# A change to a kernel

A Trainium2 kernel in raw Bass. Each change is traced through the code before it is run; then its result is given, and at the end why.

## The inputs

From the reference program:

~~~python
kernel_name = 'mk_recurrent_d1_jaxref_r8_9545c3'
~~~

The reference program's inputs, by name, type and shape:

~~~text
L0_attn_qkv: float32 [2, 1024, 256]
L0_attn_in_proj: float32 [768, 256]
L0_attn_in_proj_bias: float32 [768]
L0_attn_out_w: float32 [256, 256]
L0_attn_out_b: float32 [256]
L0_attn_alibi_slopes: float32 [16]
L0_ffn_w_norm: float32 [256]
L0_ffn_w_router: float32 [256, 32]
L0_ffn_w_gate: float32 [32, 256, 176]
L0_ffn_w_up: float32 [32, 256, 176]
L0_ffn_w_down: float32 [32, 176, 256]
L0_ffn_sw_gate: float32 [256, 704]
L0_ffn_sw_up: float32 [256, 704]
L0_ffn_sw_down: float32 [704, 256]
L0_ffn_w_shared_gate: float32 [256, 1]
~~~

## The kernel

This version passes the check below. Parts that the changes do not touch are left out, as marked.

~~~python
from contextlib import ExitStack
import concourse.bass as bass
from concourse import mybir
F32 = mybir.dt.float32
F32R = mybir.dt.float32r
BF16 = mybir.dt.bfloat16
I32 = mybir.dt.int32
U32 = mybir.dt.uint32
ALU = mybir.AluOpType
ACT = mybir.ActivationFunctionType
AX_X = mybir.AxisListType.X
P = 128
B, S, D = 2, 1024, 256
T = B * S
NT = T // P
NQ = S // P
KC = D // P
H = 16
DH = D // H
E, TOPK, F, CAP = 32, 4, 176, 128
# ... lines 21 to 24 left out
SCALE = float(DH) ** -0.5
FLOOR = 1e-10
# ... lines 27 to 30 left out
UNITS = B * H
SLOTS = 4
SPLIT_ROWS = 6 * DH
SHIFT = SPLIT_ROWS
ROWS = SHIFT + 3 + 12
BLK = 256
BROWS = 65
O_BANK, AUX = 5, 6
# ... lines 39 to 48 stand in the diff
P1_BANK = [0, 2, 0, 2, 0, 1, 0, 2]
P2_BANK = [4, 4, 4, 4, 3, 3, 3, 3]
P2_LATE = [4, 0, 4, 0, 3, 0, 3, 0]
def prob_offset(s):
    return 9 * P * s if s < NQ // 2 else P * (10 * (NQ - 1 - s) + 1)
# ... lines 54 to 76 left out
def build(nc, x, in_proj, in_b, out_w, out_b, slopes, w_norm, w_router, w_gate, w_up, w_down,
          sw_gate, sw_up, sw_down, w_sg, out):
    ctx = ExitStack()
    with ctx:
        def sb(name, shape, dt=F32):
            return ctx.enter_context(nc.sbuf_tensor(name, shape, dt))
        def sem(name):
            return ctx.enter_context(nc.semaphore(name))
        def dram(name, shape, dt=F32):
            return nc.dram_tensor(name, shape, dt, kind="Internal").ap()
        xf_rows = dram("xf_rows", (T, D + E))
        moe_rows = dram("moe_rows", (T + CAP, D))
        q_parts = dram("q_parts", (3, B * D, S), BF16)
        k_parts = dram("k_parts", (3, B * D, S), BF16)
        q_alibi = dram("q_alibi", (UNITS, 15, S), BF16)
        k_alibi = dram("k_alibi", (UNITS, 15, S), BF16)
        att_rows = dram("att_rows", (B * D, S))
        XN = sb("XN", [P, NT, D])
        STACKS = sb("STACKS", [P, 2 * SLOTS, S], BF16)
        stf = STACKS[:, :, :].rearrange("p a s -> p (a s)").bitcast(F32)
        XF = stf.rearrange("p (t d) -> p t d", d=D)
        XNT = sb("XNT", [P, KC, T])
        XFT = sb("XFT", [P, KC, T])
        SH = XNT[:, :, :].rearrange("p a (t d) -> p (a t) d", d=D)
        ATTS = XN[:, :, :].rearrange("p t d -> p (t d)").rearrange("p (a b s) -> p a b s", b=B, a=KC)
        PROJ = [stf[:, 512 * n:512 * (n + 1)] for n in (0, 1, 4, 5)]
        VS = sb("VS", [P, UNITS, NQ * DH])
        PB = sb("PB", [P, 2, 36 * P])
        pbf = PB[:, :, :].rearrange("p a n -> p (a n)")
        OH = pbf[:, 0:1024].bitcast(BF16).rearrange("p (t k e) -> p t k e", t=NT, k=TOPK)
        PROD = pbf[:, 3072:4096].bitcast(BF16).rearrange("p (t k e) -> p t k e", t=NT, k=TOPK)
# ... lines 108 to 129 left out
        RW = sb("RW", [P, KC, E + 1])
        B3 = sb("B3", [BROWS, 2 * D], BF16)
        BQK = sb("BQK", [P, 6])
        BQS = sb("BQS", [P, 6])
# ... lines 134 to 146 left out
        MV = sb("MV", [P, NT, 2])
        WNC = sb("WNC", [P, KC])
        ET = sb("ET", [P, 2, BLK])
        NRM = sb("NRM", [P, 6, NT])
        NR2 = sb("NR2", [P, 6, NT])
# ... lines 152 to 154 left out
        LE = pbf[:, 8448:8960].rearrange("p (t e) -> p t e", e=E)
        ZS = sb("ZS", [P, NT])
        ZR = sb("ZR", [P, NT])
        SGE = sb("SGE", [P, NT])
        SG = sb("SG", [P, NT])
        IO32 = sb("IO32", [P, E])
        IDXF = sb("IDXF", [P, NT, TOPK])
        PK = sb("PK", [P, NT, TOPK])
# ... lines 163 to 166 left out
        TABS = sb("TABS", [P, E * 2], I32)
        TS = sb("TS", [P, KC, B])
        VSUM = sb("VSUM", [P, KC, B])
        UL = sb("UL", [P, UNITS])
        NEGM = sb("NEGM", [P, 2, NQ])
        LSUM = sb("LSUM", [P, 2, NQ])
# ... lines 173 to 178 left out
        VH = sb("VH", [P, 2, NQ, 2 * DH])
        OEV = sb("OEV", [P, SLOTS, 2, P])
        SEL = OEV[:, :, :, :].rearrange("p r t q -> p (r t q)").rearrange("p (k c d) -> p k c d", k=8, c=4)
        XES = sb("XES", [P, 2 * (D + E) + KC * P])
        XE = XES[:, 0:2 * (D + E)].rearrange("p (r d) -> p r d", r=2)
        XET = XES[:, 2 * (D + E):].rearrange("p (c m) -> p c m", c=KC)
        IDX = sb("IDX", [P, SLOTS, 2], I32)
        RT = sb("RT", [P, BLK])
        HE = sb("HE", [FE, 2, CAP])
        HN = sb("HN", [CAP, F])
# ... lines 189 to 196 left out
        LG = hsf[:, 768:768 + NT * (E + 1)].rearrange("p (t e) -> p t e", e=E + 1)
        MB = RT[:, :].bitcast(BF16).rearrange("p (t e) -> p t e", e=E)
        QV = [pbf[:, o:o + 512] for o in (4096, 4608, 5120)] + [ET[:, :, :].rearrange("p a n -> p (a n)")]
        SPL = [t.bitcast(BF16).rearrange("p (a t) -> p a t", a=3)
               for t in (*(pbf[:, o:o + 768] for o in (5632, 6400, 7168)), XES[:, 0:768])]
        RING = len(SPL)
# ... lines 203 to 209 left out
        rw_loaded = sem("rw_loaded")
        row_loaded = sem("row_loaded")
# ... lines 212 to 217 left out
        dve_self = sem("dve_self")
        xn_ready = sem("xn_ready")
        xf_ready = sem("xf_ready")
        stat_ready = sem("stat_ready")
        router_scaled = sem("router_scaled")
        sqrt_ready = sem("sqrt_ready")
        pro_ready = [sem(f"pro_ready{b}") for b in range(8)]
        pro_free = [sem(f"pro_free{b}") for b in range(8)]
        qv_ready = sem("qv_ready")
        rest_ready = sem("rest_ready")
        second_ready = sem("second_ready")
        split_ready = sem("split_ready")
        split_stored = [sem(f"split_stored{r}") for r in range(4)]
        alibi_ready = sem("alibi_ready")
        slope_rows_ready = sem("slope_rows_ready")
        int_rows_ready = sem("int_rows_ready")
        alibi_stored = sem("alibi_stored")
        router_shifted = sem("router_shifted")
        router_exp = sem("router_exp")
        onehot_ready = sem("onehot_ready")
        probs_ready = sem("probs_ready")
# ... lines 239 to 241 left out
        xf_stored = sem("xf_stored")
        moe_started = sem("moe_started")
        tsum_ready = sem("tsum_ready")
# ... lines 245 to 282 left out
        att_loaded = [sem(f"att_loaded{b}") for b in range(B)]
        x_again = [sem(f"x_again{b}") for b in range(B)]
# ... lines 285 to 297 left out
        def bank(n):
            return PSB[:, n % 8, :]
# ... lines 300 to 314 left out
        def unit(it, k, per=1, add=0):
            return it * (SLOTS * per) + (per * k + add)
        def turn(it, k, n, per=1, add=0):
            return it * (SLOTS // n * per) + (per * (k // n) + add)
# ... lines 319 to 349 left out
        def _(sp):
            x_t = x.rearrange("b (t p) d -> p (b t) d", p=P)
            for g in range(4):
                sp.dma_start(XN[:, 4 * g:4 * g + 4, :], x_t[:, 4 * g:4 * g + 4, :]).then_inc(x_loaded[g], 16)
# ... lines 354 to 356 left out
            sp.dma_start(RW[:, :, 0:E], w_router.rearrange("(a p) e -> p a e", p=P)).then_inc(rw_loaded, 16)
            sp.dma_start(RW[:, :, E:E + 1], w_sg.rearrange("(a p) e -> p a e", p=P),
                         allow_slow_non_contiguous=True).then_inc(rw_loaded, 16)
            sp.dma_start(WNC[:, :], w_norm.rearrange("(c p) -> p c", p=P),
                         allow_slow_non_contiguous=True).then_inc(rw_loaded, 16)
            sp.dma_start(WN[:, :], w_norm.partition_broadcast(P)).then_inc(row_loaded, 16)
            sp.dma_start(BR[:, D:2 * D], out_b.rearrange("(a d) -> a d", a=1)).then_inc(row_loaded, 16)
            sp.dma_start(BR[:, 0:D], in_b[2 * D:3 * D].rearrange("(a d) -> a d", a=1)).then_inc(row_loaded, 16)
            sp.dma_start(BQK[:, :], in_b.rearrange("(m p) -> p m", p=P),
                         allow_slow_non_contiguous=True).then_inc(row_loaded, 16)
            for w, places in ((sw_gate, STAGE[0]), (sw_up, STAGE[1])):
                for r in range(SLOTS):
                    a, f0 = r // 2, r % 2 * (FS // 2)
                    sp.dma_start(places[r], w[a * P:(a + 1) * P, f0:f0 + FS // 2]).then_inc(sw_loaded, 16)
# ... lines 371 to 379 stand in the diff
                                    (ka, 0, 0), (ka, 2, 1), (qa, 1, 2), (qa, 3, 3)):
                    source = SROW if src is None else \
                        IROW[:, src:src + 1, :].broadcast_to([H, 3, S])
                    sp.dma_start(dst[:, :, r, :], source).then_inc(alibi_stored, 16)
                sp.dma_start(k_alibi[b * H:(b + 1) * H, 0:3], ONER.unsqueeze(1).broadcast_to([H, 3, S]))\
# ... lines 385 to 396 stand in the diff
                r0 = b * D + m % 2 * P
# ... lines 398 to 409 stand in the diff
                one = rows[:, bass.ds(u_head, DH), :]
                r = 0
                for first, parts, times in runs:
                    n = parts * times
                    src = one[first:first + parts]
                    if times > 1:
                        src = src.broadcast_to([n, DH, S])
                    sp.dma_start(t[r * DH:(r + n) * DH, :], src).then_inc(semaphore, 16)
# ... lines 418 to 420 left out
            def load_queries(u_head, u, slot):
                load_operand(QS[slot], q_parts, ((0, 3, 1), (0, 2, 1), (0, 1, 1)), q_alibi, u_head, u, stack_loaded[slot])
            def load_keys(u_head, u, slot):
                load_operand(KS[slot], k_parts, ((0, 1, 3), (1, 1, 2), (2, 1, 1)), k_alibi, u_head, u, stack_loaded[slot])
            def load_stack(u_head, u, slot):
                load_queries(u_head, u, slot)
                load_keys(u_head, u, slot)
            def load_expert(u, slot):
                sp.dma_start(WGU[slot][:, :, 0:F], w_gate[bass.ds(u, 1)].rearrange("o (a p) f -> p (o a) f", p=P))\
                    .then_inc(expert_loaded[slot], 16)
                sp.dma_start(WGU[slot][:, :, F:2 * F], w_up[bass.ds(u, 1)].rearrange("o (a p) f -> p (o a) f", p=P))\
                    .then_inc(expert_loaded[slot], 16)
                sp.dma_start(WD[slot][:, :, :], w_down[bass.ds(u, 1)].rearrange("o (a p) d -> p (o a) d", p=FE))\
# ... lines 434 to 449 stand in the diff
            sp.wait_ge(place_free, 4)
            for u in range(4):
                load_expert(u, u)
            for r in range(RING):
                sp.wait_ge(split_stored[r], 16 * len(range(r, 16, RING)))
            def phase(it, k):
                if k >= 1 and exists(it, k + 3):
                    hold(sp, p2_ready, unit(it, k, NQ))
                    load_stack(unit(it, k, DH, 3 * DH), unit(it, k, 1, 3), (k + 3) % SLOTS)
# ... lines 459 to 477 left out
            def store_heads(it, k):
                hold(sp, o_evacuated, unit(it, k, 1, 1))
                if isinstance(it, int) and k >= DIRECT:
                    d0 = (k - DIRECT) * DH
                    rows = ATTS[d0:d0 + DH, 1, 1, :].rearrange("d (t q) -> d t q", q=P)
                    if k == UNITS - 1:
                        for c in (0, 2):
                            sp.dma_start(rows[:, c:NQ - c:NQ - 1 - 2 * c, :], OEV[32 * c:32 * c + DH, k % SLOTS, :, :])\
                                .then_inc(last_rows[c], 16)
                        return
                else:
                    rows = att_rows[bass.ds(unit(it, k, DH), DH), :].rearrange("d (t q) -> d t q", q=P)
                for c in range(4):
                    sp.dma_start(rows[:, c:NQ - c:NQ - 1 - 2 * c, :], OEV[32 * c:32 * c + DH, k % SLOTS, :, :])\
# ... lines 492 to 495 left out
            def load_again(k):
                n = k - AGAIN[0]
                if n < 3:
                    heads = D // DH if n < 2 else DIRECT
                    for r in range(SLOTS):
                        sp.wait_ge(o_stored[r], 64 * (heads // SLOTS + 1))
                    sp.wait_ge(moe_started, 32)
# ... lines 503 to 508 left out
            def load_experts_sum():
# ... lines 510 to 512 left out
                moe_t = moe_rows[0:T].rearrange("(t p) d -> p t d", p=P)
# ... lines 514 to 529 left out
        def _(pe):
            def begin(n):
                if n >= 8:
                    pe.wait_ge(pro_free[n % 8], n // 8)
                return bank(n)
            pe.wait_ge(w_loaded, 32)
            pe.wait_ge(mask_ready, 5)
            for m in range(4):
                o = begin(W0 + m)
# ... lines 539 to 542 left out
                ins.then_inc(pro_ready[(W0 + m) % 8], 1)
            def transpose_rows(base, src_t, ready):
                for g in range(8):
                    o = begin(base + g)
                    pe.wait_ge(ready, 2 * g + 2)
                    for a in range(2):
                        for c in range(KC):
                            ins = pe.transpose(o[:, (2 * a + c) * P:(2 * a + c + 1) * P],
# ... lines 551 to 571 stand in the diff
                pe.matmul(o, LT[:, :], MB[:, :, :].rearrange("p t e -> p (t e)"), start=True, stop=False,
                          skip_group_check=True)
                for t in range(NT - 1):
                    ins = pe.matmul(o[:, (t + 1) * E:NT * E].rearrange("p (a e) -> p a e", e=E), ONEB[:, :],
                                    MB[:, t, :].unsqueeze(1).broadcast_to([P, NT - 1 - t, E]),
                                    start=False, stop=(t == NT - 2), skip_group_check=True)
                ins.then_inc(pro_ready[POS0 % 8], 1)
            def place_choices(g):
                o = bank(POS0)[:, 0:2 * E].rearrange("p (w e) -> p w e", w=2)
                pe.wait_ge(place_ready, g + 1)
                for n in range(16 * g, 16 * g + 16):
                    t, kk = n // TOPK, n % TOPK
                    ins = pe.matmul(o, PLACE[:, g % 2, n % 16, :], IDS[:, t, kk, :, :],
                                    start=(n == 0), stop=(n == NT * TOPK - 1))
                ins.then_inc(place_free, 1)
            def qk(b):
# ... lines 588 to 603 stand in the diff
                                 B3[:, first:first + D].unsqueeze(1).broadcast_to([BROWS, 2, D]),
# ... lines 605 to 610 stand in the diff
                    for c in range(KC):
                        pe.matmul(o[:, a * D:(a + 1) * D], XNT[:, c, t * P:(t + 1) * P],
                                  WIT[:, c, 2 * D:3 * D], start=(c == 0 and a == 0), stop=False,
# ... lines 614 to 620 stand in the diff
                                    start=(c == 0), stop=(c == KC - 1))
            ins.then_inc(pro_ready[U0 % 8], 1)
            pe.wait_ge(vsum_ready, KC)
            pe.wait_ge(const_ready, 6)
            for h in range(8):
                ins = pe.matmul(o[:, 64 + 4 * h:68 + 4 * h], SEL[:, h, :, :].rearrange("p c d -> p (c d)"),
                                VSUM[:, :, :].rearrange("p m b -> p (m b)"), start=True, stop=True)
            ins.then_inc(pro_ready[U0 % 8], 1)
            for b in range(8):
                pe.wait_ge(pro_free[b], PRO_TASKS // 8)
# ... lines 631 to 861 left out
        def _(act):
            def task(n):
                act.wait_ge(pro_ready[n % 8], n // 8 + 1)
                return bank(n)
            def evacuate(n, dst, src):
                act.activation(dst, src, ACT.Copy).then_inc(pro_free[n % 8], 1)
            act.wait_ge(stat_ready, 1)
            act.activation(NRM[:, 1, :], NRM[:, 0, :], ACT.Sqrt).then_inc(sqrt_ready, 1)
            act.wait_ge(stat_ready, 2)
            act.activation(NR2[:, 1, :], NR2[:, 0, :], ACT.Sqrt).then_inc(sqrt_ready, 1)
            act.preload_act_table_set("exp_and_others")
            for m in range(3):
                n = W0 + m
                evacuate(n, WIT[:, :, 2 * m * P:(2 * m + 2) * P].rearrange("p c (a m) -> p a c m", a=2),
                         task(n).rearrange("p (a c m) -> p a c m", a=2, c=KC))
            evacuate(W0 + 3, OWT[:, :, :].rearrange("p c (a m) -> p a c m", a=2),
                     task(W0 + 3).rearrange("p (a c m) -> p a c m", a=2, c=KC))
            def evacuate_rows(base, dst):
                for g in range(8):
                    n = base + g
# ... lines 882 to 888 stand in the diff
                act.activation(SGE[:, :], LG[:, :, E], ACT.Tanh, scale=0.5).then_inc(router_exp, 1)
            def second_part(i):
                act.wait_ge(rest_ready, i + 1)
                act.activation(SPL[i % RING][:, 1, :], QV[i % RING], ACT.Copy).then_inc(second_ready, 1)
            def qk(b):
                for j in range(8):
                    n, i, m = qk_task(b, j), 8 * b + j, j % 4
                    scale = SCALE if m < 2 else 1.0
                    o = task(n)
                    if i >= RING:
                        act.wait_ge(split_ready, i - RING + 1)
                        act.wait_ge(split_stored[i % RING], 16 * (i // RING))
# ... lines 901 to 913 stand in the diff
                evacuate(V0 + g, values_of(g), products_of(V0 + g))
            o = task(U0)
            for m in range(KC):
                act.activation(VSUM[:, m, :], o[:, B * m:B * m + B], ACT.Identity, bias=BQS[:, 4 + m:5 + m], scale=FLOOR)\
                    .then_inc(vsum_ready, 1)
            act.wait_ge(pro_ready[U0 % 8], U0 // 8 + 2)
            act.activation(UL[:, :].rearrange("p (b m h) -> p h m b", b=B, m=KC),
                           o[:, 64:64 + 32].rearrange("p (h m b) -> p h m b", h=8, b=B), ACT.Copy)\
                .then_inc(pro_free[U0 % 8], 1)
            def exp1(it, k, s):
# ... lines 924 to 929 left out
                act.activation(sc, sc, ACT.Exp, bias=NEGM[:, par, i:i + 1],
                               accum_out=LSUM[:, par, i:i + 1]).then_inc(exp1_done, 1)
# ... lines 932 to 952 left out
            def shared(it, k, task_):
# ... lines 954 to 957 left out
                else:
# ... lines 959 to 962 left out
                    act.activation(dst, o[:, 0:D], ACT.Copy, scale=SGB[:, which:which + 1]).then_inc(shared_out, 1)
            def weigh(it, k):
# ... lines 965 to 968 left out
                act.activation(YE[:, k % 2, :], o[:, 0:D], ACT.Copy,
                               scale=XE[:, k % 2, bass.ds(unit(it, k, 1, D), 1)]).then_inc(ye_ready, 1)
            def projected(g):
                act.wait_ge(fin_mm, g + 1)
                act.activation(PROJ[g], PSB[:, PROJECT_BANK[g], :], ACT.Copy, scale=0.5).then_inc(part_out, 1)
# ... lines 974 to 982 left out
            def turn_rows(it, k):
                o = aux_task(it, k, TR)
                act.activation(XET[:, :, :].rearrange("p c m -> p (c m)"), o[:, 0:D], ACT.Copy).then_inc(xet_ready, 1)
            def phase(it, k):
# ... lines 987 to 1023 left out
                if block:
                    tanh_gate(it, w, GU, CAP, F)
# ... lines 1026 to 1033 left out
            d0 = (UNITS - 1 - DIRECT) * DH
            rows = ATTS[d0:d0 + DH, 1, 1, :].rearrange("d (t q) -> d t q", q=P)
            for c in (1, 3):
                act.dma_start(rows[:, c:NQ - c:NQ - 1 - 2 * c, :], OEV[32 * c:32 * c + DH, (UNITS - 1) % SLOTS, :, :])\
                    .then_inc(last_rows[c], 16)
        @block.vector
        def _(dve):
            link = Link(dve, dve_self)
            def root(stats, n):
                dve.wait_ge(sqrt_ready, n)
                link(dve.reciprocal(stats[:, 2, :], stats[:, 1, :]))
                link(dve.tensor_tensor(stats[:, 3, :], stats[:, 2, :], stats[:, 2, :], ALU.mult))
                link(dve.tensor_tensor(stats[:, 4, :], stats[:, 3, :], stats[:, 0, :], ALU.mult))
                link(dve.tensor_scalar(stats[:, 3, :], stats[:, 4, :], -0.5, 1.5, ALU.mult, ALU.add))
                link(dve.tensor_tensor(stats[:, 5, :], stats[:, 3, :], stats[:, 2, :], ALU.mult))
            for t in range(NT):
                dve.wait_ge(x_loaded[t // 4], 16)
                ins = dve.bn_stats(BNS[:, t, :], XN[:, t, :])
# ... lines 1052 to 1056 left out
            for t in range(NT):
                ins = dve.bn_aggr(MV[:, t, :], BNS[:, t, :])
                ins.then_inc(dve_self, 1)
                link.n += 1
            dve.wait_ge(dve_self, link.n)
            dve.tensor_scalar(NRM[:, 0, :], MV[:, :, 1], LN_EPS, None, ALU.add).then_inc(stat_ready, 1)
            dve.wait_ge(stat_ready, 1)
# ... lines 1064 to 1069 stand in the diff
            link(dve.tensor_tensor(SLR[:, 0:1], SL[:, :], SLB[:, 0:1], ALU.subtract))
            link(dve.tensor_copy(SLB[:, 1:2], SLR[:, 0:1]))
            link(dve.tensor_tensor(SLR[:, 1:2], SLR[:, 0:1], SLB[:, 1:2], ALU.subtract))
            link(dve.tensor_copy(SLB[:, 2:3], SLR[:, 1:2]))
            link(dve.tensor_copy(SLP[:, :], SLB[:, :]))
            for p in range(3):
                ins = dve.tensor_scalar(SROW[:, p, :], ONER, SLP[:, p:p + 1], None, ALU.mult)
# ... lines 1077 to 1098 stand in the diff
                dve.tensor_tensor(LG[:, 8 * g:8 * g + 8, :], bank(n).rearrange("p (t e) -> p t e", e=64)[:, :, 0:E + 1],
                                  NR2[:, 5, 8 * g:8 * g + 8].unsqueeze(2).broadcast_to([P, 8, E + 1]), ALU.mult)\
                    .then_inc(pro_free[n % 8], 1)
            for n in (R0, R0 + 1):
                dve.wait_ge(pro_free[n % 8], n // 8 + 1)
            for t in range(NT):
                dve.max(V8[:, t, :], LG[:, t, 0:E]).then_inc(dve_self, 1)
                link.n += 1
            dve.wait_ge(dve_self, link.n)
            for t in range(NT):
                dve.max_index(I8[:, t, :], V8[:, t, :], LG[:, t, 0:E]).then_inc(dve_self, 1)
                link.n += 1
            dve.wait_ge(dve_self, link.n)
            link(dve.tensor_copy(IDXF[:, :, :], I8[:, :, 0:TOPK]))
            dve.wait_ge(const_ready, 5)
            for n in range(W0, W0 + 4):
                dve.wait_ge(pro_free[n % 8], 1)
            link(dve.tensor_tensor(OH, IO32[:, :].unsqueeze(1).unsqueeze(1).broadcast_to([P, NT, TOPK, E]),
                                   IDXF[:, :, :].unsqueeze(3).broadcast_to([P, NT, TOPK, E]), ALU.is_equal))
            link(dve.tensor_tensor(PROD[:, :, 0:2, :], OH[:, :, 0:2, :], OH[:, :, 2:4, :], ALU.add))
            dve.tensor_tensor(MB[:, :, :], PROD[:, :, 0, :], PROD[:, :, 1, :], ALU.add).then_inc(onehot_ready, 1)
            dve.tensor_tensor(LS0[:, :, :], LG[:, :, 0:E], V8[:, :, 0:1].broadcast_to([P, NT, E]), ALU.subtract)\
                .then_inc(router_shifted, 1)
            for t in range(NT):
# ... lines 1123 to 1133 stand in the diff
                for n in range(16 * g, 16 * g + 16):
# ... lines 1135 to 1148 stand in the diff
                dve.wait_ge(place_free, 4)
                link(dve.tensor_copy(DUMP[:, :], o[:, E:2 * E]))
                link(dve.scalar_tensor_tensor(out=TOK[:, :], in0=DUMP[:, :], scalar=float(P), in1=o[:, 0:E],
                                              op0=ALU.mult, op1=ALU.add))
                dve.tensor_scalar(table[:, :, 0], TOK[:, :], -1.0, 0.0, ALU.add, ALU.max).then_inc(pro_free[POS0 % 8], 1)
# ... lines 1154 to 1182 stand in the diff
                dve.wait_ge(pro_ready[n % 8], n // 8 + 1)
                dve.tensor_copy(values_of(g), products_of(n)).then_inc(pro_free[n % 8], 1)
            def row_max(it, k, s):
                i, par = step_tile(s), k % 2
                base = P1_BANK[s] * 512
# ... lines 1188 to 1190 left out
                dve.tensor_reduce(NEGM[:, par, i:i + 1], psf[:, base:base + (i + 1) * P], AX_X, ALU.max,
                                  negate=True).then_inc(max_ready, 1)
            def clamp(it, k, s):
                dve.wait_ge(exp2_done, unit(it, k, NQ, s + 1))
                p = PB[:, k % 2, prob_offset(s):prob_offset(s) + (s + 1) * P]
                dve.tensor_scalar(p, p, FLOOR, 0.0, ALU.subtract, ALU.max).then_inc(clamp_done, 1)
# ... lines 1197 to 1202 left out
            def silu_up(it, k, task_, dst, rows, cols=BLK):
# ... lines 1204 to 1210 left out
                dve.scalar_tensor_tensor(out=RT[0:rows, 0:cols], in0=ET[0:rows, z % 2, 0:cols], scalar=1.0,
                                         in1=psum[:, 0:cols], op0=ALU.add, op1=ALU.mult).then_inc(silu_chain, 1)
                dve.wait_ge(silu_chain, n + 1)
                dve.scalar_tensor_tensor(out=dst, in0=RT[0:rows, 0:cols], scalar=0.5, in1=psum[:, cols:2 * cols],
                                         op0=ALU.mult, op1=ALU.mult).then_inc(silu_done, 1)
# ... lines 1216 to 1231 left out
            def evacuate_heads(it, k):
# ... lines 1233 to 1237 left out
                dve.tensor_scalar(OEV[:, slot, :, :], PSB[:, O_BANK, 0:2 * P].rearrange("p (t q) -> p t q", q=P),
                                  ul, None, ALU.add).then_inc(o_evacuated, 1)
            dve.wait_ge(pro_free[U0 % 8], U0 // 8 + 1)
            def gate(g):
                c = slice(512 * g, 512 * (g + 1))
                dve.wait_ge(fin_e, g + 1)
                dve.scalar_tensor_tensor(out=MOE[:, c], in0=TANH[g], scalar=1.0, in1=MOE[:, c],
                                         op0=ALU.add, op1=ALU.mult).then_inc(fin_gate, 1)
            def last_sum():
                c = slice(512 * (NT // 2 - 1), 512 * (NT // 2))
                dve.wait_ge(moe_loaded[NT // 2 - 1], 16)
                dve.tensor_tensor(MOE[:, c], MOE[:, c], SH.rearrange("p t d -> p (t d)")[:, c], ALU.add).then_inc(fin_z, 1)
            def early_product(g):
                dve.wait_ge(part_out, g + 1)
                dve.wait_ge(fin_gate, g + 1)
                dve.tensor_tensor(TANH[g], PROJ[g], MOE[:, 512 * g:512 * (g + 1)], ALU.mult).then_inc(fin_early, 1)
            def product(g):
# ... lines 1255 to 1257 left out
                dve.scalar_tensor_tensor(out=TANH[g], in0=PSB[:, PROJECT_BANK[g], :], scalar=0.5, in1=MOE[:, c],
                                         op0=ALU.mult, op1=ALU.mult).then_inc(fin_product, 1)
            def add_input(g):
# ... lines 1261 to 1264 left out
                dve.tensor_tensor(x_late, x_late, TANH[g], ALU.add).then_inc(fin_out, 1)
# ... lines 1266 to 1325 left out
        def _(pool):
# ... lines 1327 to 1346 left out
            for r, pattern in enumerate(([[P, NQ], [0, P]], [[0, NQ], [1, P]], [[-P, NQ], [0, P]],
                                         [[0, NQ], [-1, P]])):
                pool.iota(IROW[:, r, :].rearrange("p (t q) -> p t q", q=P), pattern, base=0, channel_multiplier=0,
                          allow_small_or_imprecise_dtypes=True).then_inc(int_rows_ready, 1)
            pool.memset(ZROW, 0.0).then_inc(int_rows_ready, 1)
# ... lines 1352 to 1354 left out
            for c in range(4):
                ins = pool.tensor_copy(SEL[:, :, c, 0:DH], IDF[:, :].rearrange("p (k d) -> p k d", d=DH))
# ... lines 1357 to 1359 left out
            pool.iota(IOC[:, :], [[1, CAP]], base=0, channel_multiplier=0,
# ... lines 1361 to 1363 left out
            pool.iota(IOP[:, 1:2], [[0, 1]], base=T + 1, channel_multiplier=1,
                      allow_small_or_imprecise_dtypes=True).then_inc(const_ready, 1)
            pool.wait_ge(row_loaded, 64)
            link(pool.tensor_copy(B3[0:1, :], BR[:, :]))
            link(pool.tensor_tensor(BREST[:, :], BR[:, :], B3[0:1, :], ALU.subtract))
            link(pool.tensor_copy(BPART[:, :], BREST[:, :]))
            link(pool.tensor_copy(B3[32:33, :], BPART[:, :]))
            pool.tensor_tensor(B3[64:65, :], BREST[:, :], BPART[:, :], ALU.subtract).then_inc(bias_ready, 1)
            pool.wait_ge(bias_ready, 1)
            pool.memset(VH[:, :, :, :], 0.0).then_inc(const_ready, 1)
            pool.wait_ge(xn_ready, NT)
# ... lines 1375 to 1380 left out
            def chain(it, k):
# ... lines 1382 to 1386 left out
                pool.tensor_scalar(LNS[:, :], lsum.bitcast(I32), LN_SLOPE, LN_BASE, ALU.mult, ALU.add)\
# ... lines 1388 to 1391 left out
                pool.tensor_tensor(cc, NEGM[:, par, :], LNS[:, :], ALU.add).then_inc(c_chain, 1)
                hold(pool, seed_exp, n + 1)
                pool.tensor_tensor(t, lsum, LEX[:, :], ALU.mult).then_inc(c_chain, 1)
                hold(pool, c_chain, unit(it, k, 11, 2))
                pool.tensor_scalar(t, t, -1.0, None, ALU.add).then_inc(c_chain, 1)
                hold(pool, c_chain, unit(it, k, 11, 3))
                pool.tensor_scalar(a, t, -1 / 3, 0.5, ALU.mult, ALU.add).then_inc(c_chain, 1)
                hold(pool, c_chain, unit(it, k, 11, 4))
                pool.tensor_tensor(a, a, t, ALU.mult).then_inc(c_chain, 1)
                hold(pool, c_chain, unit(it, k, 11, 5))
                pool.tensor_scalar(a, a, -1.0, None, ALU.add).then_inc(c_chain, 1)
                hold(pool, c_chain, unit(it, k, 11, 6))
                pool.tensor_tensor(a, a, t, ALU.mult).then_inc(c_chain, 1)
                hold(pool, c_chain, unit(it, k, 11, 7))
                pool.tensor_tensor(cc, cc, a, ALU.add).then_inc(c_chain, 1)
                hold(pool, c_chain, unit(it, k, 11, 8))
                pool.tensor_copy(C3[:, 0, :], cc).then_inc(c_chain, 1)
                hold(pool, c_chain, unit(it, k, 11, 9))
                pool.tensor_tensor(t, cc, C3[:, 0, :], ALU.subtract).then_inc(c_chain, 1)
                hold(pool, c_chain, unit(it, k, 11, 10))
# ... lines 1412 to 1417 stand in the diff
                    a, f0 = r // 2, r % 2 * (FS // 2)
                    w = places[r]
                    h = high[:, a, f0:f0 + FS // 2]
# ... lines 1421 to 1426 stand in the diff
                return tile[:, start:start + n] if isinstance(start, int) else tile[:, bass.ds(start, n)]
            def prepare_values(it, k):
                par = k % 2
                if k >= 2:
                    hold(pool, pv_done, unit(it, k, 2, -2))
                vflat = VS[:, :, :].rearrange("p u n -> p (u n)")
                pool.tensor_copy(VH[:, par, :, 0:DH],
                                 sbuf_cols(vflat, unit(it, k, NQ * DH), NQ * DH)
                                 .rearrange("p (t d) -> p t d", d=DH)).then_inc(v_ready, 1)
            def gather(it, k):
# ... lines 1437 to 1441 left out
                pool.indirect_dma_start(
                    out=XE[:, par, :], out_offset=None, in_=xf_rows,
                    in_offset=bass.IndirectOffsetOnAxis(ap=IDX[:, slot, 0:1].bitcast(U32), axis=0),
                    bounds_check=T - 1, oob_is_err=False).then_inc(xe_loaded[par], 16)
            def copy_block(it, k):
                c0 = turn(it, k, SLOTS, BLK)
                src = XFT[:, :, c0:c0 + BLK] if isinstance(c0, int) else XFT[:, :, bass.ds(c0, BLK)]
                pool.tensor_copy(XFH[:, :, :], src).then_inc(block_ready, 1)
                hold(pool, block_ready, turn(it, k, SLOTS, 2, 1))
                pool.tensor_tensor(XFL[:, :, :], src, XFH[:, :, :].bitcast(F32), ALU.subtract).then_inc(block_ready, 1)
            def copy_scales(it, k):
                if k >= SLOTS:
                    hold(pool, *aux_done(it, k - 1, SB))
                pool.tensor_copy(SGB[:, :], sbuf_cols(SG, turn(it, k, SLOTS, 2), 2)).then_inc(scale_ready, 1)
            def add_shared(it, k):
# ... lines 1457 to 1459 left out
                rows = moe_rows[bass.ds(turn(it, k, SLOTS, BLK, -BLK), BLK), :].rearrange("(t p) d -> p t d", p=P)
                pool.dma_start(rows, tiles, accum_op=ALU.add).then_inc(shared_added, 16)
            def scatter(it, k):
# ... lines 1463 to 1469 left out
                pool.indirect_dma_start(
                    out=moe_rows, out_offset=bass.IndirectOffsetOnAxis(ap=IDX[:, slot, 1:2].bitcast(U32), axis=0),
                    in_=YE[:, par, :], in_offset=None, bounds_check=T + CAP - 1, oob_is_err=True,
                    compute_op=ALU.add).then_inc(moe_added, 16)
            pool.wait_ge(table_ready, 1)
            pool.wait_ge(xf_stored, 32)
            pool.wait_ge(moe_started, 32)
# ... lines 1477 to 1526 left out
~~~

## The check

Each version is built for the chip and then run in the instruction-level simulator with its race detector on. The run must end, and the outputs must be finite and agree with the reference within bounds. A version can fail by a data race, a semaphore race, a deadlock, NaN or inf, wrong values, a read of memory that it has not written, or a refusal by the build. The simulator fills memory that was never written with NaN and refuses most reads of bytes that still belong to an earlier tile. The race detector takes semaphore waits and drains, with what follows from them, as order. Queue order serves between TensorE's matmuls and transposes, except in the row-tile case below; on another engine it does not order a compute instruction's write after an earlier compute instruction's read, whatever the distance. It also counts as data races, when nothing orders them, two engines on one PSUM bank and 32-partition quadrant, reads included; two matmuls from different row tiles of one tiling mode into one bank and quadrant; and two Pool instructions in which different Q7 cores both read or both write the same 16 partitions, the cores being counted from each operand's start partition. A wait on an engine's compute instruction covers its earlier compute instructions. Most reads of SBUF or PSUM bytes last written under another tensor's name are refused, padding included.

## Change 1, to the kernel above

~~~diff
--- before.py
+++ after.py
@@ -39,10 +39,10 @@
 TR, SA, GU, SB, DN = range(5)
 AUX_TASKS = 5
 C_COL = 256
-W0, XN0, R0, XF0, QK0, POS0, QK1, V0, U0 = 0, 4, 12, 14, 22, 26, 31, 39, 47
+W0, XN0, QK0, R0, XF0, QK1, POS0, V0, U0 = 0, 4, 12, 20, 22, 30, 38, 39, 47
 PRO_TASKS = 48
 def qk_task(b, j):
-    return QK1 + j if b else QK0 + j + (j >= 4)
+    return (QK1 if b else QK0) + j
 def step_tile(s):
     return NQ - 1 - s
 AHEAD = 2 * NQ
@@ -371,9 +371,7 @@
             sp.dma_start(SWD[:, 0:NF - 1, :], sw_down[0:P * (NF - 1), :].rearrange("(a p) d -> p a d", p=P))\
                 .then_inc(sw_loaded, 16)
             sp.dma_start(SWD[0:FSZ[-1], NF - 1, :], sw_down[P * (NF - 1):FS, :]).then_inc(sw_loaded, 16)
-            sp.wait_ge(slope_rows_ready, 1)
-            sp.wait_ge(int_rows_ready, 5)
-            for b in range(B):
+            def store_alibi(b):
                 qa = q_alibi[b * H:(b + 1) * H, 3:15].rearrange("h (p r) s -> h p r s", r=4)
                 ka = k_alibi[b * H:(b + 1) * H, 3:15].rearrange("h (p r) s -> h p r s", r=4)
                 for dst, r, src in ((qa, 0, None), (qa, 2, None), (ka, 1, None), (ka, 3, None),
@@ -385,12 +383,6 @@
                     .then_inc(alibi_stored, 16)
                 sp.dma_start(q_alibi[b * H:(b + 1) * H, 0:3], ZROW.unsqueeze(1).broadcast_to([H, 3, S]))\
                     .then_inc(alibi_stored, 16)
-            sp.wait_ge(xn_ready, NT)
-            sp.dma_start(moe_rows[0:T].rearrange("(t p) d -> p t d", p=P), XN[:, :, :]).then_inc(moe_started, 16)
-            sp.dma_start(moe_rows[T:T + CAP], XN[:, 0, :]).then_inc(moe_started, 16)
-            sp.wait_ge(xf_ready, NT)
-            rows_t = xf_rows.rearrange("(t p) d -> p t d", p=P)
-            sp.dma_start(rows_t[:, :, 0:D], XF).then_inc(xf_stored, 16)
             def store_parts(n):
                 b, tg, m = n // 8, n // 4 % 2, n % 4
                 parts = (q_parts if m < 2 else k_parts)
@@ -398,12 +390,20 @@
                 sp.wait_ge(split_ready, n + 1)
                 sp.dma_start(parts[:, r0:r0 + P, tg * 512:(tg + 1) * 512].rearrange("a p t -> p a t"), SPL[n % RING])\
                     .then_inc(split_stored[n % RING], 16)
+            sp.wait_ge(xn_ready, NT)
+            sp.dma_start(moe_rows[0:T].rearrange("(t p) d -> p t d", p=P), XN[:, :, :]).then_inc(moe_started, 16)
+            sp.dma_start(moe_rows[T:T + CAP], XN[:, 0, :]).then_inc(moe_started, 16)
+            sp.wait_ge(slope_rows_ready, 1)
+            sp.wait_ge(int_rows_ready, 5)
+            store_alibi(0)
             for n in range(8):
                 store_parts(n)
-            sp.wait_ge(alibi_stored, 16 * 10 * B)
-            sp.wait_ge(probs_ready, 1)
-            sp.dma_start(rows_t[:, :, D:D + E], LE).then_inc(xf_stored, 16)
-            sp.wait_ge(xf_stored, 32)
+            sp.wait_ge(alibi_stored, 16 * 10)
+            store_alibi(1)
+            sp.wait_ge(xf_ready, NT)
+            rows_t = xf_rows.rearrange("(t p) d -> p t d", p=P)
+            sp.dma_start(rows_t[:, :, 0:D], XF).then_inc(xf_stored, 16)
+            sp.wait_ge(xf_stored, 16)
             for n in range(XF0, XF0 + 8):
                 sp.wait_ge(pro_free[n % 8], n // 8 + 1)
             def load_operand(t, rows, runs, alibi, u_head, u, semaphore):
@@ -434,16 +434,15 @@
                     .then_inc(expert_loaded[slot], 16)
             for r in range(RING):
                 sp.wait_ge(split_stored[r], 16 * len(range(r, 8, RING)))
+            load_stack(0, 0, 0)
             store_parts(8)
-            load_queries(0, 0, 0)
+            load_queries(DH, 1, 1)
             store_parts(9)
-            load_keys(0, 0, 0)
-            store_parts(10)
-            load_queries(DH, 1, 1)
-            store_parts(11)
             load_keys(DH, 1, 1)
-            for n in range(12, 16):
+            for n in range(10, 16):
                 store_parts(n)
+            sp.wait_ge(probs_ready, 1)
+            sp.dma_start(rows_t[:, :, D:D + E], LE).then_inc(xf_stored, 16)
             for u in (2, 3):
                 load_stack(u * DH, u, u)
             sp.wait_ge(sw_split, 2 * SLOTS)
@@ -551,21 +550,18 @@
                                                src_t[:, 2 * g + a, c * P:(c + 1) * P], IDF[:, :])
                     ins.then_inc(pro_ready[(base + g) % 8], 1)
             transpose_rows(XN0, XN, xn_ready)
-            pe.wait_ge(router_scaled, KC)
-            for g in range(2):
-                o = begin(R0 + g)
-                for q in range(4):
-                    n = XN0 + 4 * g + q
-                    pe.wait_ge(pro_free[n % 8], n // 8 + 1)
-                for a in range(8):
-                    t = 8 * g + a
-                    for c in range(KC):
-                        ins = pe.matmul(o[:, 64 * a:64 * a + E + 1], XNT[:, c, t * P:(t + 1) * P], RW[:, c, :],
-                                        start=(c == 0), stop=(c == KC - 1))
-                ins.then_inc(pro_ready[(R0 + g) % 8], 1)
-            transpose_rows(XF0, XF, xf_ready)
             for n in (*range(W0, W0 + 4), *range(XN0, XN0 + 8)):
                 pe.wait_ge(pro_free[n % 8], n // 8 + 1)
+            def route():
+                pe.wait_ge(router_scaled, KC)
+                for g in range(2):
+                    o = begin(R0 + g)
+                    for a in range(8):
+                        t = 8 * g + a
+                        for c in range(KC):
+                            ins = pe.matmul(o[:, 64 * a:64 * a + E + 1], XNT[:, c, t * P:(t + 1) * P], RW[:, c, :],
+                                            start=(c == 0), stop=(c == KC - 1))
+                    ins.then_inc(pro_ready[(R0 + g) % 8], 1)
             def count_choices():
                 o = begin(POS0)
                 pe.wait_ge(onehot_ready, 1)
@@ -588,16 +584,16 @@
                 for j in range(8):
                     n = qk_task(b, j)
                     tg, m = 2 * b + j // 4, j % 4
-                    if n == POS0 + 1:
+                    if n == QK1 + 4:
                         count_choices()
-                    for g in {QK1: (0, 1), QK1 + 2: (2,), QK1 + 3: (3,)}.get(n, ()):
-                        place_choices(g)
                     o = begin(n)
                     for c in range(KC):
                         ins = pe.matmul(o, WIT[:, c, m * P:(m + 1) * P], XNT[:, c, tg * 512:(tg + 1) * 512],
                                         start=(c == 0), stop=(c == KC - 1))
                     ins.then_inc(pro_ready[n % 8], 1)
             qk(0)
+            route()
+            transpose_rows(XF0, XF, xf_ready)
             qk(1)
             def add_bias(o, first):
                 return pe.matmul(o.rearrange("p (a d) -> p a d", a=2), ONEB[0:BROWS, :],
@@ -605,6 +601,8 @@
                                  start=False, stop=True, skip_group_check=True)
             pe.wait_ge(bias_ready, 1)
             for g in range(8):
+                for h in {1: (0, 1), 3: (2,), 5: (3,)}.get(g, ()):
+                    place_choices(h)
                 o = begin(V0 + g)
                 for a in range(2):
                     t = 2 * g + a
@@ -614,7 +612,7 @@
                                   skip_group_check=True)
                 add_bias(o, 0).then_inc(pro_ready[(V0 + g) % 8], 1)
             o = begin(U0)
-            pe.wait_ge(tsum_ready, 1)
+            pe.wait_ge(tsum_ready, KC * B)
             for m in range(KC):
                 for c in range(KC):
                     ins = pe.matmul(o[:, B * m:B * m + B], WIT[:, c, 2 * D + m * P:2 * D + (m + 1) * P], TS[:, c, :],
@@ -882,7 +880,6 @@
                     evacuate(n, dst[:, :, 2 * g * P:(2 * g + 2) * P].rearrange("p c (a m) -> p a c m", a=2),
                              task(n).rearrange("p (a c m) -> p a c m", a=2, c=KC))
             evacuate_rows(XN0, XNT)
-            evacuate_rows(XF0, XFT)
             def router_exponentials():
                 act.wait_ge(router_shifted, 1)
                 act.activation(LE[:, :, :], LS0[:, :, :], ACT.Exp).then_inc(router_exp, 1)
@@ -901,13 +898,18 @@
                     act.activation(QV[i % RING], o, ACT.Identity, bias=BQS[:, m:m + 1], scale=scale).then_inc(qv_ready, 1)
                     act.activation(SPL[i % RING][:, 0, :], o, ACT.Identity, bias=BQS[:, m:m + 1], scale=scale)\
                         .then_inc(pro_free[n % 8], 1)
-                    if i == 1:
+                    if i == 12:
                         router_exponentials()
-                    if i >= 1:
+                    if j >= 1:
                         second_part(i - 1)
+                second_part(8 * b + 7)
             qk(0)
+            for c in range(KC):
+                for b in range(B):
+                    act.activation(XFT[:, 0, 0:S], XNT[:, c, b * S:(b + 1) * S], ACT.Copy, accum_out=TS[:, c, b:b + 1])\
+                        .then_inc(tsum_ready, 1)
+            evacuate_rows(XF0, XFT)
             qk(1)
-            second_part(15)
             act.wait_ge(alibi_stored, 16 * 10 * B)
             for g in range(0, 8, 2):
                 task(V0 + g)
@@ -1064,6 +1066,18 @@
             link(dve.reciprocal(NR2[:, 2, :], NRM[:, 0, :]))
             link(dve.tensor_tensor(NR2[:, 3, :], MV[:, :, 1], NR2[:, 2, :], ALU.mult))
             dve.tensor_scalar(NR2[:, 0, :], NR2[:, 3, :], RMS_EPS, None, ALU.add).then_inc(stat_ready, 1)
+            root(NRM, 1)
+            for t in range(NT):
+                dve.tensor_scalar(XN[:, t, :], XN[:, t, :], MV[:, t, 0:1], NRM[:, 5, t:t + 1],
+                                  ALU.subtract, ALU.mult).then_inc(xn_ready, 1)
+            dve.wait_ge(row_loaded, 64)
+            link(dve.tensor_scalar(BQS[:, 0:2], BQK[:, 0:2], SCALE, None, ALU.mult))
+            link(dve.tensor_copy(BQS[:, 2:4], BQK[:, 2:4]))
+            link(dve.tensor_scalar(BQS[:, 4:6], BQK[:, 4:6], FLOOR * S, None, ALU.mult))
+            root(NR2, 2)
+            dve.wait_ge(rw_loaded, 48)
+            for c in range(KC):
+                dve.tensor_scalar(RW[:, c, :], RW[:, c, :], WNC[:, c:c + 1], None, ALU.mult).then_inc(router_scaled, 1)
             dve.wait_ge(slope_loaded, 16)
             dve.wait_ge(alibi_ready, 1)
             link(dve.tensor_copy(SLB[:, 0:1], SL[:, :]))
@@ -1077,22 +1091,19 @@
                 if p < 2:
                     link(ins)
             ins.then_inc(slope_rows_ready, 1)
-            root(NRM, 1)
-            for t in range(NT):
-                dve.tensor_scalar(XN[:, t, :], XN[:, t, :], MV[:, t, 0:1], NRM[:, 5, t:t + 1],
-                                  ALU.subtract, ALU.mult).then_inc(xn_ready, 1)
-            dve.wait_ge(row_loaded, 64)
-            link(dve.tensor_scalar(BQS[:, 0:2], BQK[:, 0:2], SCALE, None, ALU.mult))
-            link(dve.tensor_copy(BQS[:, 2:4], BQK[:, 2:4]))
-            link(dve.tensor_scalar(BQS[:, 4:6], BQK[:, 4:6], FLOOR * S, None, ALU.mult))
-            root(NR2, 2)
-            dve.wait_ge(rw_loaded, 48)
-            for c in range(KC):
-                dve.tensor_scalar(RW[:, c, :], RW[:, c, :], WNC[:, c:c + 1], None, ALU.mult).then_inc(router_scaled, 1)
             dve.wait_ge(xn_ready, NT)
-            for t in range(NT):
+            def normed(t):
                 dve.scalar_tensor_tensor(out=XF[:, t, :], in0=XN[:, t, :], scalar=NR2[:, 5, t:t + 1],
                                          in1=WN[:, :], op0=ALU.mult, op1=ALU.mult).then_inc(xf_ready, 1)
+            def rest(b, j):
+                n, i = qk_task(b, j), 8 * b + j
+                dve.wait_ge(qv_ready, i + 1)
+                dve.wait_ge(pro_free[n % 8], n // 8 + 1)
+                dve.tensor_tensor(QV[i % RING], QV[i % RING], SPL[i % RING][:, 0, :], ALU.subtract).then_inc(rest_ready, 1)
+            for j in range(8):
+                rest(0, j)
+                for t in (2 * j, 2 * j + 1):
+                    normed(t)
             for g in range(2):
                 n = R0 + g
                 dve.wait_ge(pro_ready[n % 8], n // 8 + 1)
@@ -1123,11 +1134,12 @@
                 dve.tensor_scalar(IDS[:, t, :, 1, :], OH[:, t], float(t), None, ALU.mult)
             dve.tensor_scalar(IDS[:, :, :, 0, :].rearrange("p t k e -> p (t k) e"), OH.rearrange("p t k e -> p (t k) e"),
                               IOP[:, 0:1], None, ALU.mult)
-            pos = bank(POS0).rearrange("p (t e) -> p t e", e=E)
-            dve.wait_ge(onehot_ready, 1)
-            dve.wait_ge(pro_ready[POS0 % 8], POS0 // 8 + 1)
-            link(dve.tensor_tensor(PROD, OH, pos.unsqueeze(2).broadcast_to([P, NT, TOPK, E]), ALU.mult))
-            link(dve.tensor_reduce(PK[:, :, :], PROD, AX_X, ALU.add))
+            def positions():
+                pos = bank(POS0).rearrange("p (t e) -> p t e", e=E)
+                dve.wait_ge(onehot_ready, 1)
+                dve.wait_ge(pro_ready[POS0 % 8], POS0 // 8 + 1)
+                link(dve.tensor_tensor(PROD, OH, pos.unsqueeze(2).broadcast_to([P, NT, TOPK, E]), ALU.mult))
+                link(dve.tensor_reduce(PK[:, :, :], PROD, AX_X, ALU.add))
             def place(g):
                 if g >= 2:
                     dve.wait_ge(place_free, g - 1)
@@ -1135,14 +1147,13 @@
                     t, kk = n // TOPK, n % TOPK
                     ins = dve.tensor_scalar(PLACE[:, g % 2, n % 16, :], IOC[:, :], PK[:, t, kk:kk + 1], None, ALU.is_equal)
                 ins.then_inc(place_ready, 1)
-            place(0)
-            place(1)
-            dve.wait_ge(router_exp, 2)
-            link(dve.tensor_reduce(ZS[:, :], LE[:, :, :], AX_X, ALU.add))
-            link(dve.reciprocal(ZR[:, :], ZS[:, :]))
-            dve.tensor_tensor(LE[:, :, :], LE[:, :, :], ZR[:, :].unsqueeze(2).broadcast_to([P, NT, E]), ALU.mult)\
-                .then_inc(probs_ready, 1)
-            link(dve.tensor_scalar(SG[:, :], SGE[:, :], 0.5, 0.5, ALU.mult, ALU.add))
+            def weights():
+                dve.wait_ge(router_exp, 2)
+                link(dve.tensor_reduce(ZS[:, :], LE[:, :, :], AX_X, ALU.add))
+                link(dve.reciprocal(ZR[:, :], ZS[:, :]))
+                dve.tensor_tensor(LE[:, :, :], LE[:, :, :], ZR[:, :].unsqueeze(2).broadcast_to([P, NT, E]), ALU.mult)\
+                    .then_inc(probs_ready, 1)
+                link(dve.tensor_scalar(SG[:, :], SGE[:, :], 0.5, 0.5, ALU.mult, ALU.add))
             def finish_table():
                 table = TABS[:, :].rearrange("p (e w) -> p e w", w=2)
                 o = bank(POS0)
@@ -1154,29 +1165,16 @@
                 link(dve.tensor_scalar(DUMP[:, :], TOK[:, :], 0.0, IOP[:, 1:2], ALU.is_equal, ALU.mult))
                 link(dve.tensor_tensor(DUMP[:, :], DUMP[:, :], TOK[:, :], ALU.add))
                 dve.tensor_scalar(table[:, :, 1], DUMP[:, :], -1.0, None, ALU.add).then_inc(table_ready, 1)
-            def third_part(i):
-                dve.wait_ge(second_ready, i + 1)
-                dve.tensor_tensor(SPL[i % RING][:, 2, :], QV[i % RING], SPL[i % RING][:, 1, :], ALU.subtract)\
-                    .then_inc(split_ready, 1)
-            def qk_split(b):
-                for j in range(8):
-                    n, i = qk_task(b, j), 8 * b + j
-                    dve.wait_ge(qv_ready, i + 1)
-                    dve.wait_ge(pro_free[n % 8], n // 8 + 1)
-                    dve.tensor_tensor(QV[i % RING], QV[i % RING], SPL[i % RING][:, 0, :], ALU.subtract).then_inc(rest_ready, 1)
-                    if i >= 1:
-                        third_part(i - 1)
-                    if i in (2, 4):
-                        place(1 + i // 2)
-                    if i == 8:
-                        finish_table()
-            qk_split(0)
-            qk_split(1)
-            third_part(15)
-            for n in range(XN0, XN0 + 8):
-                dve.wait_ge(pro_free[n % 8], n // 8 + 1)
-            dve.tensor_reduce(TS[:, :, :], XNT[:, :, :].rearrange("p c (b t) -> p c b t", b=B), AX_X, ALU.add)\
-                .then_inc(tsum_ready, 1)
+            for j in range(8):
+                rest(1, j)
+                if j == 3:
+                    positions()
+                if j in (4, 5):
+                    place(j - 4)
+            weights()
+            place(2)
+            place(3)
+            finish_table()
             dve.wait_ge(alibi_stored, 16 * 10 * B)
             for g in range(1, 8, 2):
                 n = V0 + g
@@ -1412,6 +1410,12 @@
                 pool.tensor_copy(C3[:, 1, :], t).then_inc(c_chain, 1)
                 hold(pool, c_chain, unit(it, k, 11, 11))
                 pool.tensor_tensor(C3[:, 2, :], t, C3[:, 1, :], ALU.subtract).then_inc(c_parts_ready, 1)
+            def third_part(i):
+                pool.wait_ge(second_ready, i + 1)
+                pool.tensor_tensor(SPL[i % RING][:, 2, :], QV[i % RING], SPL[i % RING][:, 1, :], ALU.subtract)\
+                    .then_inc(split_ready, 1)
+            for i in range(8):
+                third_part(i)
             pool.wait_ge(sw_loaded, 16 * 10)
             for places, high, left in ((STAGE[0], SWGH, SWGL), (STAGE[1], SWUH, SWUL)):
                 for r in range(SLOTS):
@@ -1421,6 +1425,8 @@
                     link(pool.tensor_copy(h, w))
                     pool.tensor_tensor(left[:, a, f0:f0 + FS // 2], w, h.bitcast(F32), ALU.subtract)\
                         .then_inc(sw_split, 1)
+            for i in range(8, 16):
+                third_part(i)
             for n in range(V0, V0 + 8):
                 pool.wait_ge(pro_free[n % 8], n // 8 + 1)
             def sbuf_cols(tile, start, n):
~~~

### Trace

1. Hunks in order.
 - Task numbers become QK0=12, R0=20, XF0=22, QK1=30, POS0=38, V0=39, U0=47; bank is n % 8.
 - SP: `store_alibi(b)` is split in two; the `moe_rows`, `XF` and `LE` stores move; stack loads 0 and 1 are reordered.
 - PE: `route()` and the XF transposes follow `qk(0)`; `count_choices` precedes task 34; `place_choices` moves into the V loop; `tsum_ready` is awaited at 4.
 - ACT: router exponentials move to i=12; a `second_part` closes each batch; four Copies write `XFT[:, 0, 0:S]` with `accum_out` into `TS`.
 - DVE: slope rows come later; `rest` alternates with `normed`; positions move into the second batch of `rest`, weights and table follow it; the TS reduction goes.
 - Pool: `third_part` arrives, eight on each side of the shared-weight split.

2. Are the bank counts still right? `begin(20)` waits `pro_free[4] >= 2`, met by tasks 4 and 12. `begin(28)` needs 3, the third being task 20, freed by DVE. Bank 6 runs 6, 14, 22, 30, 38, 46. `begin(38)` sits before task 34 and needs 4, whose last is task 30, already issued. `begin(46)` needs 5, which `finish_table` supplies. `begin(47)` needs `pro_free[7] >= 5`, the last from task 39 on ACT. The tasks number 48, so each bank ends at 6. The renumbering holds.

3. Can the split ring jam? At i=4 ACT waits `split_ready >= 1` and `split_stored[0] >= 16`. By then `second_part(0)` ran at j=1, Pool can run `third_part(0)`, and SP can store part 0 after `xn_ready`, `slope_rows_ready` and `int_rows_ready`. DVE raises the slope semaphore before its first `rest`. At i=7 the needs are split_ready 4 and store 3; the closing `second_part(7)` waits `rest_ready >= 8`. At i=8 the need is split_ready 5. At i=12 it is split_ready 9: `second_part(8)` ran at i=9 and `third_part(8)` follows a weight split fed by loads SP issued early. Store 8 follows the XF store and the XF0 evacuations, both complete before ACT enters `qk(1)`. At i=15, 12 is needed, with `second_part(11)` already issued. `second_ready` counts 0..7, then 8..15, with no gap.

4. Is `third_part` safe on Pool? It reads fp32 `QV` and bf16 `SPL[...,1,:]` and writes bf16 `SPL[...,2,:]`, all SBUF; the bias split already gives Pool that dtype mixture. ACT rewrites `QV` for i+4 only after `split_ready >= i+1`, covering Pool's read. Pool's next write to part 2 follows `second_ready`, behind ACT's `split_stored` wait, covering the DMA read. Closed both ways.

5. Does the routing chain deadlock? DVE finishes rest(0,7) and the 16 norms, then reads R0. PE is in the XF transposes, holding at most at `begin(28)`, and the R0 release does not depend on them. `onehot_ready` comes before rest(1,0), so count_choices can run. positions() follows rest(1,3), which is task 33, before count_choices in PE order; DVE waits there for `pro_ready[6] >= 5`. place(0) and place(1) need no release. weights() needs `router_exp` 2, raised by ACT at i=12. PE reaches g=1 and raises place_free to 2; place(2) needs 1, place(3) needs 2. At g=3 PE needs place_ready 3 and at g=5 it needs 4, both satisfiable. V tasks to 45 need only QK1 releases, so DVE evacuating no odd V task yet does no harm.

6. Is bank 6 shared unsafely? Place matmuls start after `place_ready >= 1`, behind the linked reads of the positions. V tasks 39 to 45 use banks 7, 0, 1, 2, 3, 4, 5. finish_table waits place_free 4, and task 46 waits for its release. No second user intervenes.

7. Can SP overwrite `XF` too soon? STACKS holds 8*1024 bf16, exactly 4096 fp32, so XF covers it all. Before `load_stack(0,0,0)` SP waits `xf_stored >= 16` and pro_free for tasks 22 to 29, covering DMA and transpose reads. Only then is LE's store issued, so the wait at 16 has one possible source. Units 0 to 3 use batch 0: parts 0 to 7 are awaited at 32 per ring slot, and alibi at 160, which is exactly ten DMAs.

8. The removed `xf_stored` 32 wait covered LE's read of `pbf[:, 8448:8960]`. Could attention overwrite it? Unit 1 writes the half starting at 4608. Its second-pass exponents depend on `c_parts_ready`, and Pool starts its chains after `pool.wait_ge(xf_stored, 32)`. That orders the overwrite. Alibi batch 1 is awaited at 320 by ACT and DVE before values are written and attention begins.

9. TS: ACT reads XNT that ACT itself wrote. The Trainium skill's vector page warns that same-engine read after write needs a semaphore. PE awaited every XN0 release before task 12, and ACT awaited task 12, so the order passes through PE. Each of the four accumulators has its own column; PE waits for all 4. `LSUM` already uses this overwriting accumulator form without a memset.

10. The four Copies write the same `XFT[:, 0, 0:S]`, then `evacuate_rows(XF0, XFT)` writes it again. No semaphore separates these writes. Is that a race? They are writes from one queue, with no read of XFT between. The PSUM page calls the ScalarE queue strict FIFO; the check names a write after an earlier read as unordered, and this is write after write. The last write is the real data and Pool reads it after its `pro_free` waits. It stays the weakest point, since the Trainium skill does not state completion order for such writes.

11. `normed` now overlaps the first QV and SPL writes, whereas formerly all norms preceded them. Could `WN` share those bytes? Its allocation is left out. LE, OH, PROD, QV and SPL are printed and do not meet. LS0's place is also left out, but the earlier ACT read was equally unordered with PROD and PLACE writes.

12. Ring, banks and routing close by count. The riskiest new access is the repeated scratch write into XFT, supported by same-queue write order; next is the unprinted home of WN. No certain fault appears, so a pass is forecast, with a data race as the main alternative.

Verdict before the run: it passes the check (chance of passing: 69 in 100).

### Result

The version failed with a data race.

~~~text
RaceCondition: Single-core race (core 0)
READ(BQS) without proper synchronization with prior op WRITE(BQS) which is DVE instruction #58, but this READ is only synchronized with DVE instructions through #57.
Prior Instruction I-3206 : DVE TensorScalarPtr wait:S[row_loaded]>=64 out=[dt.float32@BQS_set:[[6, 128], [1, 2]]] in=[dt.float32@BQK_set:[[6, 128], [1, 2]], 0.25] op0=AluOpType.mult reverse0=False op1=AluOpType.bypass reverse1=False apply_transpose=False is_tensor_scalar_addr=False is_scalar_tensor_tensor=False is_tensor_tensor_scan=False negate_second_output=False  update:S[dve_self]++1
Current Instruction I-2353 : ACT Activation wait:S[pro_ready4]>=2 out=[dt.float32@PB_set+4096:[[9216, 128], [1, 512]]] in=[dt.float32@PSB_set+2048:[[4096, 128], [1, 512]], dt.float32@BQS_set:[[6, 128], [1, 1]], 0.25, 0] func=ActivationFunctionType.Identity  update:S[qv_ready]++1
~~~

## Trying a fix

The reader is ACT's first `QV` activation in `qk(0)`: `QK0` = 12 gives bank 4, hence `pro_ready4 >= 2`, and `PB+4096` is `QV[0]`. The prior write, DVE #58, is the `SCALE` multiply into `BQS[:, 0:2]`. PE reaches task 12 after `transpose_rows(XN0, XN, xn_ready)`, so ACT inherits DVE order only through the last normalisation, #57. Before the change, PE also awaited `router_scaled` and `xf_ready`, both raised after the `BQS` writes; moving `route()` and the XF transposes behind `qk(0)` removed that cover. ACT needs an event after all three `BQS` writes, because m = 2, 3 read columns 2:4 and `VSUM` reads 4:6. `router_scaled` at `KC` supplies it. One wait before `qk(0)` covers every `BQS` read while the routing tasks stay where the change put them.

~~~diff
--- before.py
+++ after.py
@@ -881,4 +881,5 @@
                              task(n).rearrange("p (a c m) -> p a c m", a=2, c=KC))
             evacuate_rows(XN0, XNT)
+            act.wait_ge(router_scaled, KC)
             def router_exponentials():
                 act.wait_ge(router_shifted, 1)
~~~

DVE raises `router_scaled` after the last `BQS` write, so the wait orders all ACT reads of that tile. It needs only the early square roots and the SP loads `x_loaded`, `row_loaded` and `rw_loaded`, all issued beforehand, so no cycle arises. No count changes. The remaining risks are a second race hidden behind this one, such as the repeated scratch writes to `XFT[:, 0, 0:S]` or the unprinted home of `WN`. Chance of passing: 66 in 100.

The patched version failed with a data race.

~~~text
RaceCondition: Single-core race (core 0)
WRITE(XFT) without proper synchronization with prior op WRITE(XFT) which is Activation instruction #39, but this WRITE is only synchronized with Activation instructions through #36.
Prior Instruction I-2401 : ACT Activation out=[dt.float32@XFT_set:[[4096, 128], [1, 1024]], dt.float32@TS_set:[[4, 128], [1, 1]]] in=[dt.float32@XNT_set:[[4096, 128], [1, 1024]], 0, 1, 0] func=ActivationFunctionType.Copy  update:S[tsum_ready]++1
Current Instruction I-2402 : ACT Activation out=[dt.float32@XFT_set:[[4096, 128], [1, 1024]], dt.float32@TS_set+1:[[4, 128], [1, 1]]] in=[dt.float32@XNT_set+1024:[[4096, 128], [1, 1024]], 0, 1, 0] func=ActivationFunctionType.Copy  update:S[tsum_ready]++1
~~~

### A second try, on top of the first

The first fault is gone: the `BQS` message no longer appears, and a fault behind it shows. Both writers are the new ACT `Copy` activations with `accum_out`. The prior, #39, is c = 0, b = 0; the current one is b = 1, reading `XNT_set+1024`. Both fill `XFT[:, 0, 0:S]`. Through `rest_ready` 8, ACT is ordered behind its own instructions only to #36: 2 square roots, 4 weight and 8 `XN0` evacuations, then the `SPL` write of the eighth turn as 22 of 24 in `qk(0)`. Queue order does not close this write after write. The four copies, and the first `XFT` evacuation after them, each need the preceding copy complete. A wait on `tsum_ready` at `c * B + b + 1` after every copy supplies all four orders; the `TS` sums and scratch stay as designed.

~~~diff
--- before.py
+++ after.py
@@ -910,4 +910,5 @@
                     act.activation(XFT[:, 0, 0:S], XNT[:, c, b * S:(b + 1) * S], ACT.Copy, accum_out=TS[:, c, b:b + 1])\
                         .then_inc(tsum_ready, 1)
+                    act.wait_ge(tsum_ready, c * B + b + 1)
             evacuate_rows(XF0, XFT)
             qk(1)
~~~

The four waits ask for 1, 2, 3 and 4, each raised by the copy just issued, so none can deadlock, and PE's wait at `KC * B` keeps its total of 4. Each later increment follows the earlier wait. The last wait also orders the scratch writes before `evacuate_rows(XF0, XFT)`. What remains is a race on bytes with left-out homes, such as `WN`, `LS0` or `PLACE`, now that norms and routing overlap the `QV` work. Chance of passing: 72 in 100.

The patched version passed the check.

The pass confirms both patches together; the patched version was not run on a chip. Both reported faults are cured; no run shows whether a chip would meet the second one. `router_scaled` is later than needed: ACT now also waits for `root(NR2, 2)` and the `RW` scaling, so that part of the overlap with `qk(0)` is given up, as is any between the copies. Separate slices, `XFT[:, c, b * S:(b + 1) * S]`, would need only one wait before `evacuate_rows(XF0, XFT)`. No run tested the second patch alone.

## Why change 1 failed

Engines share data safely only through a semaphore, as the Trainium skill's architecture page has it, and a wait on an engine's compute instruction covers its earlier compute instructions but none after it. Before the change two chains protected the bias tile: the router matmuls that are now in `route()` stood before `qk(0)` on PE, and ACT ran `evacuate_rows(XF0, XFT)` first, fed by `xf_ready`. A chip could be harmed too: DVE may still be held at `dve.wait_ge(row_loaded, 64)` while ACT adds a stale bias.

The second fault has its own rule: two writes of the same bytes by ACT need a wait or an explicit drain between them, since issue order on its queue is not taken as completion. The old kernel had no scratch copies into `XFT`, and the `XF0` evacuations fill disjoint columns, so the question did not arise there.

The trace in hindsight. No step visited `BQS`. Step 1 records that `route()` now follows `qk(0)` but never says that this takes `pe.wait_ge(router_scaled, KC)` out of PE's path ahead of `QK0`. Steps 2 and 3 counted banks and ring slots and assumed the activation's other operand was ready. Asking who writes `BQS[:, m:m + 1]` would have shown the gap.

Step 10 saw the right bytes and drew the wrong conclusion: it took "strict FIFO" as completion order, and the first patched run refused it. Step 12 leaned on the same queue order and took the absence of a certain fault for a forecast of a pass. Step 9's chain through PE's `pro_free` waits holds: the patched version passed with no wait added for the `XNT` reads. The bank and ring numbers recount correctly.

Step 3 overstates one order: ACT's own program puts the `XF0` evacuations before `qk(1)`, but ACT waits for nothing that shows the XF store complete. Its conclusion of no jam stands, because that store does not depend on `qk(1)`.

To carry over. When a change moves work ahead of blocks whose waits it used to inherit, take every operand of the moved instructions, small bias tiles included, and trace a semaphore chain back to its last writer. A chain that stops at an earlier instruction of that writer's engine does not cover it. Scratch outputs count as operands too: repeated writes of the same bytes need an order between them that rests on completion, by a wait, an explicit drain or a chain of waits, even on one engine; only between TensorE's matmuls and transposes, except in the row-tile case that the check names, does queue order serve.
